# A change to a kernel

A Trainium2 kernel in raw Bass. Each change is traced through the code before it is run; then its result is given, and at the end why.

## The inputs

From the reference program:

~~~python
kernel_name = 'mk_adj_preln_d2_adj_r2_d24bcc'
_drawn_inputs = setup_inputs
def setup_inputs(seed: int=0):
    np.random.seed(seed)
    _w = jnp.asarray
    def _rec_inputs():
        import jax
        import jax.numpy as jnp
        _gk = jax.random.key(seed)
        x = -0.000929 + 1 * jax.random.normal(jax.random.fold_in(_gk, 1), (8192, 64), jnp.float32)
        _a = jax.random.bernoulli(jax.random.fold_in(_gk, 2), 0.000976562, (8192, 8192))
        _a = jnp.logical_or(_a, jnp.eye(8192, dtype=bool))
        _af = _a.astype(jnp.float32)
        _af = _af * jax.random.uniform(jax.random.fold_in(_gk, 3), (8192, 8192), jnp.float32, 0.05, 1)
        adj = _af
        return (x, adj)
    x, adj = _rec_inputs()
    def _L0_gnn_setup():
        import jax, jax.numpy as jnp
        import numpy as np
        P_DROP = 0.1
        key = jax.random.key(seed)
        k1, k2, k3 = jax.random.split(key, 3)
        N, D = (8192, 64)
        x = jax.random.normal(k1, (N, D), dtype=jnp.float32)
        adj = jax.random.uniform(k2, (N, N), dtype=jnp.float32)
        u = jax.random.uniform(k3, (N, D), dtype=jnp.float32)
        return {'x': x, 'adj': adj, 'u': u}
    _L0_gnn_all = _L0_gnn_setup()
    _L0_gnn_in = {k: v for k, v in _L0_gnn_all.items() if k in ('u',)}
    del _L0_gnn_all
    def _L1_gnn_setup():
        import jax, jax.numpy as jnp
        import numpy as np
        HOP = 2
        N = 8192
        HIDDEN = 64
        key = jax.random.key(seed)
        k1, k2, k3 = jax.random.split(key, 3)
        user_embs = jax.random.normal(k1, (N, HIDDEN), dtype=jnp.float32)
        adj = jax.random.uniform(k2, (N, N), dtype=jnp.float32)
        limit = float(np.sqrt(6.0 / (2 * HIDDEN + HIDDEN)))
        W = jax.random.uniform(k3, (HOP, 2 * HIDDEN, HIDDEN), dtype=jnp.float32, minval=-limit, maxval=limit)
        return {'user_embs': user_embs, 'adj': adj, 'W': W}
    _L1_gnn_all = _L1_gnn_setup()
    _L1_gnn_in = {k: v for k, v in _L1_gnn_all.items() if k in ('W',)}
    del _L1_gnn_all
    return {'x': x, 'adj': adj, 'L0_gnn_u': _L0_gnn_in['u'], 'L1_gnn_W': _L1_gnn_in['W']}
def setup_inputs(seed=0):
    import zlib
    import numpy as np
    out = dict(_drawn_inputs(seed))
    spreads = {}
    factors = {}
    for name, (base, spread) in spreads.items():
        noise = np.random.default_rng([zlib.crc32(name.encode()), seed]).standard_normal(out[name].shape)
        drawn = base * np.exp(spread * noise) if base else spread * noise
        out[name] = jnp.asarray(drawn.astype(out[name].dtype))
    for name, factor in factors.items():
        out[name] = (out[name] * factor).astype(out[name].dtype)
    return out
~~~

## The kernel

This version passes the check below. Parts that the changes do not touch are left out, as marked.

~~~python
from contextlib import ExitStack
import numpy as np
import concourse.bass as bass
from concourse import mybir
N, D = 8192, 64
P = 128
BLK = 512
NB = N // BLK
Q = BLK // P
KT = N // P
# ... lines 11 to 31 stand in the diff
            return ctx.enter_context(nc.sbuf_tensor(name, shape, dt))
        def bank(name, shape):
            return ctx.enter_context(nc.psum_tensor(name, shape, F32))
# ... lines 35 to 46 stand in the diff
        hs = sb("hs", [P, Q, D])
        h2s = sb("h2s", [P, Q, D])
        xs = sb("xs", [P, Q, D])
        xc = sb("xc", [P, Q, D])
        col = sb("col", [P, Q, D])
        ident = sb("ident", [P, P])
        eye2 = sb("eye2", [P, D])
        wa = sb("wa", [P, 2, D])
        wb = sb("wb", [D, 2, D])
        zeros = sb("zeros", [P, BLK], BF16)
        epsb = sb("epsb", [P, 1])
        st = sb("st", [P, 8, KT])
        psU = bank("psU", [P, BLK])
        psF = bank("psF", [P, BLK])
        psV = bank("psV", [P, BLK])
        psD1 = bank("psD1", [P, BLK])
        psD3 = bank("psD3", [P, BLK])
        psT = bank("psT", [D, BLK])
        psZ = bank("psZ", [P, Q * D])
# ... lines 66 to 74 stand in the diff
        a_var, a_std, a_x1, a_h1 = sem("a_var"), sem("a_std"), sem("a_x1"), sem("a_h1")
        b_hs, b_d1, b_T, b_hT, b_catlo, b_done, b_up, b_cat, b_fout = [sem(n) for n in (
            "b_hs", "b_d1", "b_T", "b_hT", "b_catlo", "b_done", "b_up", "b_cat", "b_fout")]
        b_z, b_h2s, b_h2, b_d3, b_d3out = [sem(n) for n in ("b_z", "b_h2s", "b_h2", "b_d3", "b_d3out")]
        b_col, b_under, b_added = sem("b_col"), sem("b_under"), sem("b_added")
        e_hs, e_T, e_hT, e_mm, e_cat, e_z, e_th, e_o, e_out = [sem(n) for n in (
            "e_hs", "e_T", "e_hT", "e_mm", "e_cat", "e_z", "e_th", "e_o", "e_out")]
        block = ctx.enter_context(nc.Block())
        def settle(eng):
# ... lines 84 to 119 stand in the diff
            with sp.Fori(1, NB) as i:
                for s in range(NB):
                    sp.wait_ge(slot_free[s % SLOTS], USES * i + s // SLOTS)
                    sp.dma_start(slot(s), adj[i * NB + s]).then_inc(slot_full[s % SLOTS], 16)
            def load(k, use, block):
                sp.wait_ge(slot_free[k], use)
                settle(sp)
                sp.dma_start(ring[:, k, :], block()).then_inc(slot_full[k], 16)
# ... lines 128 to 148 stand in the diff
                    with sp.If(b % 2 == 0):
# ... lines 150 to 168 stand in the diff
                nc.tensor.matmul(ps[:, :], zeros[:, 0:P], zeros[:, :], start=True, stop=False, skip_group_check=True)
            def one(ps, moving, h, start=False):
                for q in range(Q):
                    lo = D * (q % 2)
                    m = nc.tensor.matmul(ps[lo:lo + D, :], h(q), moving[:, q * BLK:(q + 1) * BLK],
                                         start=start and q < 2, stop=q >= Q - 2, skip_group_check=True)
                return m
            def two(ps, moving, h):
                for q in range(Q):
                    m = nc.tensor.matmul(ps[:, :], h(q), moving[:, q * BLK:(q + 1) * BLK],
                                         start=False, stop=q == Q - 1, skip_group_check=True)
                return m
            def left(j):
                return lambda q: H[:, Q * j + q, 0:D]
            def both(j):
                return lambda q: H[:, Q * j + q, :]
            def first_layer_rows():
                for q in range(Q):
                    c = slice(q * P, (q + 1) * P)
                    nc.tensor.matmul(psZ[:, q * D:(q + 1) * D], cat[:, c], eye2[:, :], start=True, stop=False)
                    m = nc.tensor.matmul(psZ[:, q * D:(q + 1) * D], fus[0:D, c], eye2[0:D, :], start=False, stop=True)
                m.then_inc(a_xp, 1)
            def transposes(src):
                for q in range(Q):
                    m = nc.tensor.transpose(psT[:, q * P:(q + 1) * P], src[:, q, :], ident[:, :])
                return m
            def weights(hop, cat=cat, hT=hT[:, 0, :]):
                for q in range(Q):
                    c = slice(q * P, (q + 1) * P)
                    nc.tensor.matmul(psZ[:, q * D:(q + 1) * D], cat[:, c], wa[:, hop, :], start=True, stop=False)
# ... lines 199 to 205 stand in the diff
                    pe.wait_ge(a_f_out, i)
                open_bank(psU)
# ... lines 208 to 215 stand in the diff
                        continue
                    if s == 0:
                        first_layer_rows()
                    pe.wait_ge(slot_full[s % SLOTS], 16 * (USES * i + s // SLOTS + 1))
                    with pe.If(i < s + 1):
                        one(psU, slot(s), left(s)).then_inc(slot_free[s % SLOTS], 1)
                    with pe.Else():
                        pe.wait_ge(a_h1, s + 1)
                        two(psF, slot(s), both(s)).then_inc(slot_free[s % SLOTS], 1)
# ... lines 225 to 230 stand in the diff
            pe.wait_ge(a_f_out, NB)
            first_layer_rows()
            fixed = lambda h: lambda q: h[:, q, :]
            def row_b(t, a=None, b=None):
                pe.wait_ge(b_fout, t + 1)
                open_bank(psF)
# ... lines 237 to 275 stand in the diff
                            pe.wait_ge(b_d3out, t)
                            pe.wait_ge(b_h2, t + 1)
                        with pe.If(b % 2 == 0):
                            one(ps, diag[:, 1 - last, :], fixed(h), start=True).then_inc(there, 1)
                        with pe.Else():
                            one(ps, diag[:, last, :], fixed(h), start=True).then_inc(there, 1)
                pe.wait_ge(b_cat, t + 1)
# ... lines 283 to 298 stand in the diff
                        pe.wait_ge(b_h2, NB + 1)
                    for q in range(Q):
                        lo = D * (q % 2)
                        x = nc.tensor.matmul(ps[lo:lo + D, :], left(1 - j)(q), ring[:, m, q * BLK:(q + 1) * BLK],
                                             start=j == 0 and q < 2, stop=j == 1 and q >= 2, skip_group_check=True)
                    x.then_inc(slot_free[m], 1)
                nc.tensor.matmul(ps[:, 0:1], zeros[:, 0:P], zeros[:, 0:1], start=False, stop=True,
                                 skip_group_check=True).then_inc(e_mm, 1)
            def turn_tail(r):
                pe.wait_ge(e_hT, r + 1)
                pe.wait_ge(e_hs, r + 1)
                settle(pe)
                transposes(hs).then_inc(e_T, 1)
            def out_tail(r, k):
                pe.wait_ge(e_cat, r + 3)
                pe.wait_ge(e_hT, r + 2)
                pe.wait_ge(e_th, r + 1)
# ... lines 316 to 337 stand in the diff
            out_tail(13, 1)
            turn_tail(15)
            out_tail(14, 0)
            out_tail(15, 1)
        @block.scalar
        def _(act):
            act.dma_start(ident[:, :], eye).then_inc(consts, 16)
            act.dma_start(eye2[0:D, :], eye[0:D, 0:D]).then_inc(consts, 16)
            act.dma_start(eye2[D:P, :], eye[0:D, 0:D]).then_inc(consts, 16)
# ... lines 347 to 355 stand in the diff
                nc.scalar.activation(cat[:, :], psU[:, :], ACT.Copy).then_inc(a_u_out, 1)
                act.wait_ge(a_var, i + 1)
                nc.scalar.activation(st[:, 2, 0:Q], st[:, 1, 0:Q], ACT.Sqrt, bias=epsb[:, 0:1],
                                     scale=1.0 / D).then_inc(a_std, 1)
            act.wait_ge(a_xp, NB)
            def row_b(t):
                act.wait_ge(b_T, t + 1)
                nc.scalar.activation(hT[:, 0, :], psT[:, :], ACT.Copy).then_inc(b_hT, 1)
                act.wait_ge(b_d1, t + 1)
                nc.scalar.activation(cat[0:D, :], psD1[0:D, :], ACT.Copy).then_inc(b_catlo, 1)
                act.wait_ge(b_h2, t + 1)
                act.wait_ge(b_d3, t + 1)
                act.wait_ge(b_z, t + 1)
                nc.scalar.activation(h2s[:, :, :], psZ[:, :].rearrange("p (q d) -> p q d", d=D),
                                     ACT.Tanh).then_inc(b_h2s, 1)
            with act.Fori(0, NB) as t:
                row_b(t)
# ... lines 373 to 380 left out
            act.sem_inc(e_hT, 1)
            act.sem_inc(e_th, 1)
            turn_tail(0, 0)
            with act.Fori(0, 7) as c:
                for k in range(1, 3):
                    r = 2 * c + k
                    turn_tail(r, k)
                    out_tail(r - 1)
            turn_tail(15, 1)
            out_tail(14)
            out_tail(15)
        @block.vector
        def _(dve):
            count = [0]
            def link(ins, base=0):
# ... lines 396 to 402 stand in the diff
                link(nc.vector.tensor_scalar(m, sum_, 1.0 / D, None, ALU.mult), base)
                link(nc.vector.tensor_tensor(xc, xin, wide(m), ALU.subtract), base)
                link(nc.vector.tensor_tensor(sq_, xc, xc, ALU.mult), base)
                nc.vector.tensor_reduce(var, sq_, AX.X, ALU.add).then_inc(var_sem, 1)
                dve.wait_ge(std_sem, var_value)
                link(nc.vector.reciprocal(r, std), base)
                link(nc.vector.tensor_scalar(m, var, 1.0 / D, EPS, ALU.mult, ALU.add), base)
                link(nc.vector.tensor_tensor(e, r, r, ALU.mult), base)
                link(nc.vector.tensor_tensor(e, e, m, ALU.mult), base)
                link(nc.vector.tensor_scalar(e, e, -0.5, 1.5, ALU.mult, ALU.add), base)
                link(nc.vector.tensor_tensor(r, r, e, ALU.mult), base)
                return nc.vector.scalar_tensor_tensor(h_out, xc, 0.0, wide(r), ALU.max, ALU.mult)
# ... lines 415 to 432 stand in the diff
                count[0] = 0
                base = base0 + per_row * i
                dve.wait_ge(a_done, i + 1)
                dve.wait_ge(a_part, i + 1)
                nc.vector.tensor_copy(fus, psF[:, :]).then_inc(a_f_out, 1)
                dve.wait_ge(a_xp, i + 1)
# ... lines 439 to 445 stand in the diff
            base0 += per_row * NB
            dve.wait_ge(a_h1, NB)
            dve.wait_ge(a_part, NB + 1)
            dve.sem_inc(b_fout, 1)
            dve.sem_inc(b_h2, 1)
            dve.sem_inc(b_added, 2)
            high = cat[D:P, :].unsqueeze(1)
            def end_row_b(t, first=False):
                own = bass.ds(NB - 1 - t, 1)
                dve.wait_ge(b_done, t + 1)
                settle(dve)
                nc.vector.tensor_tensor(high, psF[D:P, :].unsqueeze(1), part[D:P, own, :], ALU.add).then_inc(b_up, 1)
                nc.vector.tensor_copy(part[0:D, own, :], psF[0:D, :].unsqueeze(1)).then_inc(b_fout, 1)
                dve.wait_ge(b_up, t + 1)
                dve.wait_ge(b_d1, t + 1)
                nc.vector.tensor_tensor(high, psD1[D:P, :].unsqueeze(1), high, ALU.add).then_inc(b_cat, 1)
                if first:
                    dve.sem_inc(b_d3out, 1)
                else:
                    dve.wait_ge(b_d3, t + 1)
                    dve.wait_ge(b_fout, t + 1)
                    settle(dve)
                    before = bass.ds(NB - t, 1)
                    lo = part[0:D, before, :]
                    nc.vector.tensor_tensor(lo, psD3[0:D, :].unsqueeze(1), lo, ALU.add)
                    nc.vector.tensor_copy(part[D:P, before, :], psD3[D:P, :].unsqueeze(1)).then_inc(b_d3out, 1)
# ... lines 472 to 497 stand in the diff
                nc.vector.tensor_tensor(cat2[:, k % 2, :].unsqueeze(1), (psU, psV)[k % 2][:, :].unsqueeze(1),
                                        part[:, bass.ds(NB - 1 - r, 1), :], ALU.add).then_inc(e_cat, 1)
            def out_tail(r):
                dve.wait_ge(e_th, r + 2)
                settle(dve)
                rows = X[:, bass.ds(Q * (NB - 1) - Q * r, Q), :]
                nc.vector.tensor_tensor(rows, xs[:, :, :], rows, ALU.add).then_inc(e_o, 1)
            sum_tail(0, 0)
            dve.wait_ge(b_d3, NB + 1)
            nc.vector.tensor_tensor(part[0:D, 0, :], psD3[0:D, :], part[0:D, 0, :], ALU.add)
            nc.vector.tensor_copy(part[D:P, 0, :], psD3[D:P, :]).then_inc(b_d3out, 1)
            with dve.Fori(0, 7) as c:
                for k in range(1, 3):
                    r = 2 * c + k
                    sum_tail(r, k)
                    out_tail(r - 1)
            dve.wait_ge(b_d3out, NB + 1)
            dve.wait_ge(e_z, 14)
            nc.vector.tensor_copy(cat2[:, 1, :], part[:, 0, :]).then_inc(e_cat, 1)
            out_tail(14)
            out_tail(15)
        @block.gpsimd
        def _(pool):
            pool.sem_inc(a_part, 1)
            with pool.Fori(0, NB) as i:
                pool.wait_ge(a_f_out, i + 1)
                settle(pool)
                nc.gpsimd.tensor_copy(part[D:P, bass.ds(i, 1), :], fus[D:P, :].unsqueeze(1)).then_inc(a_part, 1)
# ... lines 526 to 551 stand in the diff
                pool.wait_ge(e_o, r + 2)
                settle(pool)
                pool.dma_start(out[NB - 1 - r], X[:, bass.ds(Q * (NB - 1) - Q * r, Q), :]
                               .rearrange("p q d -> p (q d)")).then_inc(e_out, 16)
            pool.wait_ge(b_d1, NB)
            nc.gpsimd.tensor_copy(hs[:, :, :], H[:, Q * (NB - 1):, 0:D]).then_inc(e_hs, 1)
            pool.wait_ge(b_h2, NB + 1)
            with pool.Fori(1, NB) as r:
                pool.wait_ge(e_T, r + 1)
                settle(pool)
                h2_of(r)
                store(r - 1)
            pool.wait_ge(e_o, NB + 1)
            pool.dma_start(out[0], X[:, 0:Q, :].rearrange("p q d -> p (q d)")).then_inc(e_out, 16)
            pool.wait_ge(e_out, 16 * NB)
def kernel(x, adj, L0_gnn_u, L1_gnn_W):
    import concourse.bacc as bacc
    from concourse.bass_utils import run_bass_kernel_spmd
    def tiles(a):
        return np.ascontiguousarray(np.asarray(a).reshape(KT, P, D).transpose(1, 0, 2)).reshape(P, KT * D)
    blocks = np.asarray(adj).reshape(NB, BLK, NB, Q, P).transpose(0, 2, 4, 3, 1)
    arrays = {
        "adj": np.ascontiguousarray(blocks).reshape(NB * NB, P, Q * BLK),
        "x": tiles(x),
        "u": tiles(L0_gnn_u),
        "w": np.ascontiguousarray(L1_gnn_W),
        "eye": np.eye(P, dtype=np.float32),
    }
    nc = bacc.Bacc("TRN2", target_bir_lowering=False, num_devices=1)
    ins = {k: nc.dram_tensor(f"{k}_dram", a.shape, F32, kind="ExternalInput").ap() for k, a in arrays.items()}
    out = nc.dram_tensor("out_dram", (NB, P, Q * D), F32, kind="ExternalOutput").ap()
    gnn_program(nc, ins["adj"], ins["x"], ins["u"], ins["w"], ins["eye"], out)
    r = run_bass_kernel_spmd(nc, [{f"{k}_dram": a for k, a in arrays.items()}], core_ids=[0])
    got = r.results[0]["out_dram"]
    return np.asarray(got).reshape(NB, P, Q, D).transpose(0, 2, 1, 3).reshape(N, D)
~~~

## The check

Each version is built for the chip and then run in the instruction-level simulator with its race detector on. The run must end, and the outputs must be finite and agree with the reference within bounds. A version can fail by a data race, a semaphore race, a deadlock, NaN or inf, wrong values, a read of memory that it has not written, or a refusal by the build. The simulator fills memory that was never written with NaN and refuses most reads of bytes that still belong to an earlier tile.

## Change 1, to the kernel above

~~~diff
--- before.py
+++ after.py
@@ -11,21 +11,43 @@
 SLOTS = 8
 USES = NB // SLOTS
 ITEMS = SLOTS // 2
-SETS = NB // ITEMS
+SETS = range(1, NB // ITEMS)
+SHORT = range(1, ITEMS + 1)
+PIECES = [1, 3, 4, 4, 4]
 EPS = 1e-5
 P_DROP = 0.1
-PRE = 4
-PT = KT // PRE
 F32 = mybir.dt.float32
 BF16 = mybir.dt.bfloat16
 ALU = mybir.AluOpType
 ACT = mybir.ActivationFunctionType
 AX = mybir.AxisListType
 def rows_in(a):
-    return ITEMS if a < SETS - 1 else ITEMS - 1
+    return ITEMS if a < SETS[-1] else ITEMS - 1
 def fours_before(a):
-    return sum(rows_in(c) * (c + 1) for c in range(a))
-ALL_FOURS = fours_before(SETS)
+    return sum(rows_in(c) * (c + 1) for c in SETS if c < a)
+def short_row(t):
+    place = sum(2 * r - 2 if r > 2 else r for r in SHORT if r < t)
+    number = sum(r - 2 for r in SHORT if 2 < r < t)
+    for s in range(t):
+        yield False, s, 0, place, None
+        place += 1
+        if s < t - 2:
+            yield True, s, 0, place, number
+            place += 1
+            number += 1
+SHORT_BLOCKS = 1 + max(x[3] for t in SHORT for x in short_row(t))
+SHORT_UNDER = 1 + max(x[4] for t in SHORT for x in short_row(t) if x[0])
+def long_row(a):
+    for q in range(a + 1):
+        for k in range(ITEMS):
+            place = SHORT_BLOCKS + SLOTS * (fours_before(a) + q) + 2 * k
+            yield False, ITEMS * q + k, max(0, k - ITEMS * (a - q)), place, None
+            yield (True, ITEMS * q + k, max(0, k + 2 - ITEMS * (a - q)), place + 1,
+                   SHORT_UNDER + ITEMS * (fours_before(a) + q) + k)
+B_BLOCKS = SHORT_BLOCKS + SLOTS * fours_before(SETS[-1] + 1)
+B_UNDER = SHORT_UNDER + ITEMS * fours_before(SETS[-1] + 1)
+def diag_buffer(t):
+    return 2 + t if t < 2 else t % 2
 def gnn_program(nc, adj, x, u, w, eye, out):
     with ExitStack() as ctx:
         def sb(name, shape, dt=F32):
@@ -35,12 +57,13 @@
         def sem(name):
             return ctx.enter_context(nc.semaphore(name))
         ring = sb("ring", [P, SLOTS, Q * BLK])
-        diag = sb("diag", [P, 2, Q * BLK])
+        diag = sb("diag", [P, 4, Q * BLK])
         H = sb("H", [P, KT, 2 * D])
         X = sb("X", [P, KT, D])
         part = sb("part", [P, NB + 1, BLK])
-        U_ = sb("U_", [P, PT * D])
-        sq = sb("sq", [P, PT * D])
+        per = BLK // D
+        U_ = part[:, 0:KT // per, :].rearrange("p i (t d) -> p (i t) d", d=D)
+        scratch = part[:, KT // per:KT // per + 2, :].rearrange("p i (t d) -> p (i t) d", d=D)
         cat2 = sb("cat2", [P, 2, BLK])
         cat, fus = cat2[:, 0, :], cat2[:, 1, :]
         hT = sb("hT", [D, 2, BLK])
@@ -66,9 +89,9 @@
         slot_full = [sem(f"slot_full{k}") for k in range(SLOTS)]
         slot_free = [sem(f"slot_free{k}") for k in range(SLOTS)]
         diag_full, consts = sem("diag_full"), sem("consts")
-        x_in = [sem(f"x_in{k}") for k in range(PRE)]
-        u_in = [sem(f"u_in{k}") for k in range(PRE)]
-        u_used, h0_ready, pre_var, pre_std = sem("u_used"), sem("h0_ready"), sem("pre_var"), sem("pre_std")
+        x_in = [sem(f"x_in{k}") for k in range(len(PIECES))]
+        u_in = [sem(f"u_in{k}") for k in range(len(PIECES))]
+        h0_ready, pre_var, pre_std = sem("h0_ready"), sem("pre_var"), sem("pre_std")
         zero_ready = sem("zero_ready")
         dchain, settled = sem("dchain"), sem("settled")
         a_done, a_u_out, a_f_out, a_part, a_xp = [sem(n) for n in ("a_done", "a_u_out", "a_f_out", "a_part", "a_xp")]
@@ -84,36 +107,31 @@
             eng.sem_inc(settled, 1)
         def slot(s):
             return ring[:, s % SLOTS, :]
-        def upper(eng, b, a, q, k, then, otherwise):
-            if q < a or k == 0:
-                return then()
-            with eng.If(b > k - 1):
+        def among(eng, b, a, least, then, otherwise):
+            if least == 0:
                 then()
-            with eng.Else():
+            elif least >= rows_in(a):
                 otherwise()
-        def under(eng, b, a, q, k, then, otherwise):
-            least = k + 2 - ITEMS * (a - q)
-            if least <= 0:
-                return then()
-            if least >= rows_in(a):
-                return otherwise()
-            with eng.If(b > least - 1):
-                then()
-            with eng.Else():
-                otherwise()
-        def fours(a, b):
-            return fours_before(a) + (a + 1) * b
+            else:
+                with eng.If(b > least - 1):
+                    then()
+                with eng.Else():
+                    otherwise()
+        def slot_use(place, a=None, b=None):
+            use = USES * NB + place // SLOTS
+            return place % SLOTS, use if a is None else use + (a + 1) * b
+        def number_of(number, a=None, b=None):
+            return number if a is None else number + ITEMS * (a + 1) * b
         @block.sync
         def _(sp):
-            for k in range(PRE):
-                sp.dma_start(X[:, k * PT:(k + 1) * PT, :],
-                             x[:, k * PT * D:(k + 1) * PT * D]).then_inc(x_in[k], 16)
-                if k >= 1:
-                    sp.wait_ge(u_used, k)
-                sp.dma_start(U_[:, :], u[:, k * PT * D:(k + 1) * PT * D]).then_inc(u_in[k], 16)
-                if k == 0:
-                    for s in range(SLOTS):
-                        sp.dma_start(slot(s), adj[s]).then_inc(slot_full[s], 16)
+            last = 0
+            for k, blocks in enumerate(PIECES):
+                lo, hi = Q * last, Q * (last + blocks)
+                sp.dma_start(X[:, lo:hi, :], x[:, lo * D:hi * D]).then_inc(x_in[k], 16)
+                sp.dma_start(U_[:, lo:hi, :], u[:, lo * D:hi * D]).then_inc(u_in[k], 16)
+                for s in range(last, min(last + blocks, SLOTS)):
+                    sp.dma_start(slot(s), adj[s]).then_inc(slot_full[s], 16)
+                last += blocks
             for s in range(SLOTS, NB):
                 sp.wait_ge(slot_free[s % SLOTS], s // SLOTS)
                 sp.dma_start(slot(s), adj[s]).then_inc(slot_full[s % SLOTS], 16)
@@ -128,21 +146,25 @@
             def skip(k, use):
                 sp.wait_ge(slot_free[k], use)
                 sp.sem_inc(slot_full[k], 16)
-            sp.dma_start(diag[:, 0, :], adj[NB * NB - 1]).then_inc(diag_full, 16)
-            for a in range(SETS):
+            sp.dma_start(diag[:, diag_buffer(0), :], adj[NB * NB - 1]).then_inc(diag_full, 16)
+            for t in SHORT:
+                for is_under, s, _, place, _ in short_row(t):
+                    m, use = slot_use(place)
+                    block_at = NB * (NB - 1 - s) + NB + 1 - t if is_under else NB * (NB - 1 - t) + NB - 1 - s
+                    sp.wait_ge(slot_free[m], use)
+                    sp.dma_start(ring[:, m, :], adj[block_at]).then_inc(slot_full[m], 16)
+                if t >= ITEMS:
+                    sp.wait_ge(b_d3, t)
+                sp.dma_start(diag[:, diag_buffer(t), :], adj[(NB + 1) * (NB - 1 - t)]).then_inc(diag_full, 16)
+            for a in SETS:
                 with sp.Fori(0, rows_in(a)) as b:
-                    for q in range(a + 1):
-                        use = USES * NB + fours(a, b) + q
-                        for k in range(ITEMS):
-                            s = ITEMS * q + k
-                            upper(sp, b, a, q, k,
-                                  lambda: load(2 * k, use, lambda: adj[NB * NB - 1 - s - NB * (ITEMS * a + 1) - NB * b]),
-                                  lambda: skip(2 * k, use))
-                            under(sp, b, a, q, k,
-                                  lambda: load(2 * k + 1, use, lambda: adj[nc.s_assert_within(
-                                      NB * (NB - 1 - s) + NB - ITEMS * a - b, 0, NB * NB - 1,
-                                      skip_runtime_bounds_check_because="only rows with b > 0 get here where a is 0")]),
-                                  lambda: skip(2 * k + 1, use))
+                    for is_under, s, least, place, _ in long_row(a):
+                        m, use = slot_use(place, a, b)
+                        among(sp, b, a, least,
+                              lambda: load(m, use, lambda: adj[
+                                  NB * (NB - 1 - s) + NB - ITEMS * a - b if is_under else
+                                  NB * NB - 1 - s - NB * (ITEMS * a + 1) - NB * b]),
+                              lambda: skip(m, use))
                     sp.wait_ge(b_d3, ITEMS * a + 1 + b)
                     settle(sp)
                     where = NB * NB - 1 - (NB + 1) * (ITEMS * a + 1) - (NB + 1) * b
@@ -150,19 +172,20 @@
                         sp.dma_start(diag[:, 1, :], adj[where]).then_inc(diag_full, 16)
                     with sp.Else():
                         sp.dma_start(diag[:, 0, :], adj[where]).then_inc(diag_full, 16)
-            def load_tail(r, j, use, row):
-                load((2 * r + j) % SLOTS, use, lambda: adj[NB * row + 1 - j])
-            base = USES * NB + ALL_FOURS
+            def load_tail(r, j, c, row):
+                m, use = slot_use(B_BLOCKS + 2 * r + j)
+                load(m, use + c, lambda: adj[NB * row + 1 - j])
             for j in range(2):
-                load_tail(0, j, base, NB - 1)
+                load_tail(0, j, 0, NB - 1)
             with sp.Fori(0, 3) as c:
-                for k in range(ITEMS):
+                for k in range(1, 1 + ITEMS):
                     for j in range(2):
-                        load_tail(1 + k, j, base + (1 + k) // ITEMS + c, NB - 2 - k - ITEMS * c)
+                        load_tail(k, j, c, NB - 1 - k - ITEMS * c)
             for j in range(2):
-                load_tail(13, j, base + 3, 2)
-            sp.wait_ge(slot_free[4], base + 3)
-            sp.dma_start(ring[:, 4, :], adj[NB]).then_inc(slot_full[4], 16)
+                load_tail(13, j, 0, 2)
+            m, use = slot_use(B_BLOCKS + 28)
+            sp.wait_ge(slot_free[m], use)
+            sp.dma_start(ring[:, m, :], adj[NB]).then_inc(slot_full[m], 16)
         @block.tensor
         def _(pe):
             def open_bank(ps):
@@ -199,7 +222,6 @@
                     m = nc.tensor.matmul(psZ[:, q * D:(q + 1) * D], hT[:, c], wb[:, hop, :], start=False, stop=True)
                 return m
             pe.wait_ge(zero_ready, 1)
-            pe.wait_ge(consts, 16 * 6)
             def row_a(i, first):
                 if not first:
                     pe.wait_ge(a_u_out, i)
@@ -208,8 +230,7 @@
                 open_bank(psF)
                 for s in range(NB):
                     if first:
-                        if s % (NB // PRE) == 0:
-                            pe.wait_ge(h0_ready, s // (NB // PRE) + 1)
+                        pe.wait_ge(h0_ready, 1 + sum(s >= sum(PIECES[:k + 1]) for k in range(len(PIECES))))
                         pe.wait_ge(slot_full[s % SLOTS], 16 * (s // SLOTS + 1))
                         m = one(psU, slot(s), left(s))
                         m.then_inc(slot_free[s % SLOTS], 1)
@@ -225,6 +246,7 @@
                 nc.tensor.matmul(psU[:, 0:1], zeros[:, 0:P], zeros[:, 0:1], start=False, stop=True,
                                  skip_group_check=True).then_inc(a_done, 1)
             row_a(0, True)
+            pe.wait_ge(consts, 16 * 6)
             with pe.Fori(1, NB) as i:
                 row_a(i, False)
             pe.wait_ge(a_u_out, NB)
@@ -237,39 +259,48 @@
                 pe.wait_ge(b_hs, t + 1)
                 settle(pe)
                 transposes(hs).then_inc(b_T, 1)
-                for q in range(0 if a is None else a + 1):
-                    use = USES * NB + fours(a, b) + q
-                    for k in range(ITEMS):
-                        s = ITEMS * q + k
-                        item = ITEMS * (fours(a, b) + q) + k
-                        def pass_slot(m):
-                            pe.wait_ge(slot_full[m], 16 * use + 16)
-                            pe.sem_inc(slot_free[m], 1)
-                        def right():
-                            pe.wait_ge(slot_full[2 * k], 16 * use + 16)
-                            pe.wait_ge(b_h2, s + 2)
-                            two(psF, ring[:, 2 * k, :], both(NB - 1 - s)).then_inc(slot_free[2 * k], 1)
-                        def below():
-                            if k == 0:
-                                pe.wait_ge(b_col, t)
-                            pe.wait_ge(slot_full[2 * k + 1], 16 * use + 16)
-                            pe.wait_ge(b_added, item + 1)
-                            m = one((psU, psV)[k % 2], ring[:, 2 * k + 1, :], fixed(col), start=True)
-                            m.then_inc(slot_free[2 * k + 1], 1)
-                            nc.tensor.matmul((psU, psV)[k % 2][:, 0:1], zeros[:, 0:P], zeros[:, 0:1], start=False, stop=True,
-                                             skip_group_check=True).then_inc(b_under, 1)
-                        def none_below():
-                            pe.wait_ge(b_added, item + 2)
-                            pe.sem_inc(b_under, 1)
-                            pass_slot(2 * k + 1)
-                        upper(pe, b, a, q, k, right, lambda: pass_slot(2 * k))
-                        under(pe, b, a, q, k, below, none_below)
+                rows = long_row(a) if a else short_row(t) if t else ()
+                seen = False
+                for is_under, s, least, place, number in rows:
+                    m, use = slot_use(place, a, b)
+                    full = 16 * use + 16
+                    def right():
+                        pe.wait_ge(slot_full[m], full)
+                        pe.wait_ge(b_h2, s + 2)
+                        two(psF, ring[:, m, :], both(NB - 1 - s)).then_inc(slot_free[m], 1)
+                    def below():
+                        if not seen:
+                            pe.wait_ge(b_col, t - 2)
+                        pe.wait_ge(slot_full[m], full)
+                        pe.wait_ge(b_added, nth + 1)
+                        ps = (psU, psV)[number % 2]
+                        one(ps, ring[:, m, :], fixed(col), start=True).then_inc(slot_free[m], 1)
+                        nc.tensor.matmul(ps[:, 0:1], zeros[:, 0:P], zeros[:, 0:1], start=False, stop=True,
+                                         skip_group_check=True).then_inc(b_under, 1)
+                    def none_below():
+                        pe.wait_ge(b_added, nth + 2)
+                        pe.sem_inc(b_under, 1)
+                        pass_slot()
+                    def pass_slot():
+                        pe.wait_ge(slot_full[m], full)
+                        pe.sem_inc(slot_free[m], 1)
+                    if is_under:
+                        nth = number_of(number, a, b)
+                        among(pe, b, a, least, below, none_below)
+                        seen = seen or least == 0
+                    else:
+                        among(pe, b, a, least, right, pass_slot)
                 nc.tensor.matmul(psF[:, 0:1], zeros[:, 0:P], zeros[:, 0:1], start=False, stop=True,
                                  skip_group_check=True).then_inc(b_done, 1)
                 pe.wait_ge(diag_full, 16 * t + 16)
                 if a is None:
-                    one(psD1, diag[:, 0, :], fixed(hs), start=True).then_inc(b_d1, 1)
-                    pe.sem_inc(b_d3, 1)
+                    one(psD1, diag[:, diag_buffer(t), :], fixed(hs), start=True).then_inc(b_d1, 1)
+                    if t == 0:
+                        pe.sem_inc(b_d3, 1)
+                    else:
+                        pe.wait_ge(b_d3out, t)
+                        pe.wait_ge(b_h2, t + 1)
+                        one(psD3, diag[:, diag_buffer(t - 1), :], fixed(h2s), start=True).then_inc(b_d3, 1)
                 else:
                     for last, (ps, h, there) in enumerate(((psD1, hs, b_d1), (psD3, h2s, b_d3))):
                         if last:
@@ -283,16 +314,16 @@
                 pe.wait_ge(b_catlo, t + 1)
                 pe.wait_ge(b_hT, t + 1)
                 weights(0).then_inc(b_z, 1)
-            row_b(0)
-            for a in range(SETS):
+            for t in (0, *SHORT):
+                row_b(t)
+            for a in SETS:
                 with pe.Fori(0, rows_in(a)) as b:
                     row_b(b + ITEMS * a + 1, a, b)
-            base = USES * NB + ALL_FOURS
-            def row_tail(r, k, use):
+            def row_tail(r, k, c):
                 ps = (psU, psV)[k % 2]
                 for j in range(2):
-                    m = (2 * k + j) % SLOTS
-                    pe.wait_ge(slot_full[m], 16 * use + 16)
+                    m, use = slot_use(B_BLOCKS + 2 * k + j)
+                    pe.wait_ge(slot_full[m], 16 * (use + c) + 16)
                     if j == 0:
                         pe.wait_ge(e_cat, r + 1)
                     else:
@@ -316,22 +347,23 @@
                 settle(pe)
                 weights(1, cat2[:, k % 2, :], hT[:, k % 2, :]).then_inc(e_z, 1)
             pe.sem_inc(e_T, 1)
-            row_tail(0, 0, base)
+            row_tail(0, 0, 0)
             turn_tail(0)
             pe.wait_ge(b_d3out, NB)
             one(psD3, diag[:, (NB - 1) % 2, :], fixed(h2s), start=True).then_inc(b_d3, 1)
             with pe.Fori(0, 3) as c:
                 for k in range(1, 1 + ITEMS):
                     r = ITEMS * c + k
-                    row_tail(r, k, c + base + k // ITEMS)
+                    row_tail(r, k, c)
                     turn_tail(r)
                     out_tail(r - 1, k - 1)
-            row_tail(13, 1, base + 3)
+            row_tail(13, 1, 3)
             turn_tail(13)
             out_tail(12, 0)
-            pe.wait_ge(slot_full[4], 16 * (base + 4))
+            m, use = slot_use(B_BLOCKS + 2 * 14)
+            pe.wait_ge(slot_full[m], 16 * use + 16)
             pe.wait_ge(e_cat, 14 + 1)
-            one(psU, ring[:, 4, :], left(0), start=True).then_inc(slot_free[4], 1)
+            one(psU, ring[:, m, :], left(0), start=True).then_inc(slot_free[m], 1)
             nc.tensor.matmul(psU[:, 0:1], zeros[:, 0:P], zeros[:, 0:1], start=False, stop=True,
                              skip_group_check=True).then_inc(e_mm, 1)
             turn_tail(14)
@@ -347,9 +379,12 @@
             act.dma_start(wa[0:D, :, :], w[:, 0:D, :].rearrange("k r c -> r k c")).then_inc(consts, 16)
             act.dma_start(wa[D:P, :, :], w[:, 0:D, :].rearrange("k r c -> r k c")).then_inc(consts, 16)
             act.dma_start(wb[:, :, :], w[:, D:2 * D, :].rearrange("k r c -> r k c")).then_inc(consts, 16)
-            for k in range(PRE):
+            last = 0
+            for k, blocks in enumerate(PIECES):
+                lo, hi = Q * last, Q * (last + blocks)
+                last += blocks
                 act.wait_ge(pre_var, k + 1)
-                nc.scalar.activation(st[:, 2, k * PT:(k + 1) * PT], st[:, 1, k * PT:(k + 1) * PT],
+                nc.scalar.activation(st[:, 2, lo:hi], st[:, 1, lo:hi],
                                      ACT.Sqrt, bias=epsb[:, 0:1], scale=1.0 / D).then_inc(pre_std, 1)
             with act.Fori(0, NB) as i:
                 act.wait_ge(a_done, i + 1)
@@ -396,7 +431,7 @@
                 count[0] += 1
                 ins.then_inc(dchain, 1)
                 dve.wait_ge(dchain, base + count[0])
-            def norm(xin, xc, sq_, n, k0, base, var_sem, var_value, std_sem, h_out, last_sem):
+            def norm(xin, xc, sq_, n, k0, base, var_sem, var_value, std_sem, h_out):
                 sum_, var, std, r, e, m = (st[:, j, k0:k0 + n] for j in range(6))
                 wide = lambda a: a.unsqueeze(2).broadcast_to((P, n, D))
                 link(nc.vector.tensor_reduce(sum_, xin, AX.X, ALU.add), base)
@@ -415,18 +450,18 @@
             nc.vector.memset(zeros[:, :], 0.0).then_inc(zero_ready, 1)
             link(nc.vector.memset(epsb[:, :], EPS))
             link(nc.vector.memset(st[:, :, :], 0.0))
-            for k in range(PRE):
-                a, b = k * PT, (k + 1) * PT
-                u3 = U_[:, :].rearrange("p (t d) -> p t d", d=D)
-                s3 = sq[:, :].rearrange("p (t d) -> p t d", d=D)
+            last = 0
+            for k, blocks in enumerate(PIECES):
+                lo, hi = Q * last, Q * (last + blocks)
+                last += blocks
+                h0, s3 = H[:, lo:hi, 0:D], scratch[:, 0:hi - lo, :]
                 dve.wait_ge(x_in[k], 16)
-                link(norm(X[:, a:b, :], H[:, a:b, 0:D], s3, PT, a, 0, pre_var, k + 1, pre_std, H[:, a:b, 0:D], None))
+                link(norm(X[:, lo:hi, :], h0, s3, hi - lo, lo, 0, pre_var, k + 1, pre_std, h0))
                 dve.wait_ge(u_in[k], 16)
-                link(nc.vector.tensor_scalar(s3, u3, float(np.float32(P_DROP)), float(np.float32(1.0) / np.float32(1.0 - P_DROP)),
-                                             ALU.is_ge, ALU.mult))
-                dve.sem_inc(u_used, 1)
-                nc.vector.tensor_tensor(H[:, a:b, 0:D], H[:, a:b, 0:D], s3, ALU.mult).then_inc(h0_ready, 1)
-            dve.wait_ge(h0_ready, PRE)
+                link(nc.vector.tensor_scalar(s3, U_[:, lo:hi, :], float(np.float32(P_DROP)),
+                                             float(np.float32(1.0) / np.float32(1.0 - P_DROP)), ALU.is_ge, ALU.mult))
+                nc.vector.tensor_tensor(h0, h0, s3, ALU.mult).then_inc(h0_ready, 1)
+            dve.wait_ge(h0_ready, len(PIECES))
             base0 = count[0]
             per_row = 12
             with dve.Fori(0, NB) as i:
@@ -439,7 +474,7 @@
                 rows = X[:, bass.ds(Q * i, Q), :]
                 link(nc.vector.tensor_tensor(xs[:, :, :], psZ[:, :].rearrange("p (q d) -> p q d", d=D), rows, ALU.add), base)
                 link(norm(xs[:, :, :], xc[:, :, :], h2s[:, :, :], Q, 0, base, a_var, i + 1, a_std,
-                          H[:, bass.ds(Q * i, Q), D:2 * D], None), base)
+                          H[:, bass.ds(Q * i, Q), D:2 * D]), base)
                 settle(dve)
                 nc.vector.tensor_copy(rows, xs[:, :, :]).then_inc(a_h1, 1)
                 assert count[0] == per_row
@@ -472,26 +507,32 @@
                 dve.wait_ge(b_h2s, t + 1)
                 settle(dve)
                 nc.vector.tensor_copy(H[:, bass.ds(Q * (NB - 1) - Q * t, Q), 0:D], h2s[:, :, :]).then_inc(b_h2, 1)
+            def sums(t, a=None, b=None):
+                for is_under, s, least, _, number in long_row(a) if a else short_row(t):
+                    if not is_under:
+                        continue
+                    nth = number_of(number, a, b)
+                    def add():
+                        dve.wait_ge(b_under, nth + 1)
+                        dve.wait_ge(b_added, nth + 1)
+                        nc.vector.tensor_tensor(part[:, NB - 1 - s, :], (psU, psV)[number % 2][:, :],
+                                                part[:, NB - 1 - s, :], ALU.add).then_inc(b_added, 1)
+                    def no_add():
+                        dve.wait_ge(b_under, nth + 1)
+                        dve.sem_inc(b_added, 1)
+                    among(dve, b, a, least, add, no_add)
             end_row_b(0, True)
-            for a in range(SETS):
+            for t in SHORT:
+                sums(t)
+                end_row_b(t)
+            for a in SETS:
                 with dve.Fori(0, rows_in(a)) as b:
-                    for q in range(a + 1):
-                        for k in range(ITEMS):
-                            s = ITEMS * q + k
-                            item = ITEMS * (fours(a, b) + q) + k
-                            def add():
-                                dve.wait_ge(b_under, item + 1)
-                                dve.wait_ge(b_added, item + 1)
-                                nc.vector.tensor_tensor(part[:, NB - 1 - s, :], (psU, psV)[k % 2][:, :],
-                                                        part[:, NB - 1 - s, :], ALU.add).then_inc(b_added, 1)
-                            def no_add():
-                                dve.wait_ge(b_under, item + 1)
-                                dve.sem_inc(b_added, 1)
-                            under(dve, b, a, q, k, add, no_add)
-                    end_row_b(b + ITEMS * a + 1)
+                    t = b + ITEMS * a + 1
+                    sums(t, a, b)
+                    end_row_b(t)
             dve.sem_inc(e_cat, 2)
             dve.sem_inc(e_o, 1)
-            dve.wait_ge(b_added, 2 + ITEMS * ALL_FOURS)
+            dve.wait_ge(b_added, 2 + B_UNDER)
             def sum_tail(r, k):
                 dve.wait_ge(e_mm, r + 1)
                 settle(dve)
@@ -526,26 +567,22 @@
             pool.wait_ge(a_part, NB + 1)
             pool.wait_ge(a_h1, NB)
             nc.gpsimd.tensor_copy(hs[:, :, :], H[:, Q * (NB - 1):, D:2 * D]).then_inc(b_hs, 1)
-            def h2_of_column(a, b):
-                first = nc.s_assert_within(Q * (NB - ITEMS * a) - Q * b, 0, Q * (NB - 1),
-                                           skip_runtime_bounds_check_because="only rows with b > 1 get here where a is 0")
-                pool.wait_ge(b_under, ITEMS * fours(a, b))
-                pool.wait_ge(b_h2, b + ITEMS * a + 1)
+            def row_b(t, seen):
+                pool.wait_ge(b_d1, t)
                 settle(pool)
-                nc.gpsimd.tensor_copy(col[:, :, :], H[:, bass.ds(first, Q), 0:D]).then_inc(b_col, 1)
-            for a in range(SETS):
+                nc.gpsimd.tensor_copy(hs[:, :, :], H[:, bass.ds(Q * (NB - 1) - Q * t, Q), D:2 * D]).then_inc(b_hs, 1)
+                if seen is None:
+                    return
+                if not isinstance(seen, int) or seen > 0:
+                    pool.wait_ge(b_under, seen)
+                pool.wait_ge(b_h2, t)
+                settle(pool)
+                nc.gpsimd.tensor_copy(col[:, :, :], H[:, bass.ds(Q * (NB + 1) - Q * t, Q), 0:D]).then_inc(b_col, 1)
+            for t in SHORT:
+                row_b(t, next((number for is_under, _, _, _, number in short_row(t) if is_under), None))
+            for a in SETS:
                 with pool.Fori(0, rows_in(a)) as b:
-                    t = b + ITEMS * a + 1
-                    pool.wait_ge(b_d1, t)
-                    settle(pool)
-                    nc.gpsimd.tensor_copy(hs[:, :, :], H[:, bass.ds(Q * (NB - 1) - Q * t, Q), D:2 * D]).then_inc(b_hs, 1)
-                    if a:
-                        h2_of_column(a, b)
-                    else:
-                        with pool.If(b > 1):
-                            h2_of_column(a, b)
-                        with pool.Else():
-                            pool.sem_inc(b_col, 1)
+                    row_b(b + ITEMS * a + 1, number_of(SHORT_UNDER + ITEMS * fours_before(a), a, b))
             def h2_of(r):
                 nc.gpsimd.tensor_copy(hs[:, :, :], H[:, bass.ds(Q * (NB - 1) - Q * r, Q), 0:D]).then_inc(e_hs, 1)
             def store(r):
~~~

### Trace

1. Diff, hunk by hunk.
- Constants: `SETS` becomes range(1, 4), `SHORT` 1..4, `PIECES` [1,3,4,4,4]; `short_row`, `long_row` and `diag_buffer` are added.
- Buffers: `diag` goes from 2 to 4 blocks; `U_` and the scratch become views of `part`; `sq` and `u_used` go.
- Helpers: `among`, `slot_use`, `number_of`.
- Sync: loads by pieces, rows 1..4 unrolled, `diag` loads of early rows without a wait, tail slots renumbered.
- Tensor: `consts` wait moved, `h0_ready` counts, row B bodies, `psD3` for early rows, tail.
- Scalar and vector: pieces, `sums`. Gpsimd: `col` copies only from row 3.

2. Space, in bytes per partition: ring 65536, diag 32768, H 32768, X 16384, part 34816, cat2 4096, hT 4096, five [4,64] tiles 5120, ident 512, eye2 256, wa 512, wb 512, zeros 1024, epsb 4, st 2048. The sum is 200452, against about 212992 usable. More than 12 KB remain.

3. Does `part` still hold u when someone else writes it? `U_` is blocks 0..7 (64 tiles), scratch blocks 8..9 (16 tiles, the largest piece). The first other writer is Pool's `part[D:P, i]`, after `a_f_out >= i + 1`. DVE raises that after `dve.wait_ge(h0_ready, len(PIECES))`, the last product, and each read of `U_` is in a `link`. The left-over lower halves are overwritten by `tensor_copy(part[0:D, own, :], ...)` before any add reads them. Those bytes are safe.

4. Scratch reuse between pieces: the product reads `s3`, and the next piece writes it only after several linked DVE instructions. VectorE's queue is strict FIFO, and the next `norm` starts with a linked reduce, mult and subtract, each of which waits for its own completion before the square writes `s3`. By the Trainium skill a next Vector op does not start until the pipe has emptied, unless it is one not held; the chained waits put three completed operations in between.

5. Preamble counts. PE waits 1 at s=0, 2 at 1..3, 3 at 4..7, 4 at 8..11, 5 at 12..15, which matches the cumulative 1,4,8,12,16. `row_a(0, True)` reaches `continue` before `first_layer_rows`, so no constant is needed before the moved `consts` wait; `open_bank` uses only zeros. Ring loads cover slots 0, 1..3, 4..7 and then none.

6. Ring places. Row 1: place 0. Row 2: 1,2. Row 3: 3..6 with under-block number 0 at place 4. Row 4: 7..12 with numbers 1,2. So `SHORT_BLOCKS` = 13 and `SHORT_UNDER` = 3. `fours_before` gives 0, 8, 20, 32 for 1..4. Row 5 starts at place 13: slot 5, use 32+1; k=1's under-block is place 16, slot 0, use 34. Each further b adds (a+1) uses, equal to 8(a+1) places. Phase A leaves 2·16=32 frees per slot, so the base agrees. `B_BLOCKS` = 269; tail row 13 is loaded at place 295 (slot 7, use 32+36), and PE's `row_tail(13, 1, 3)` computes place 271 plus 3, slot 7, 33+3=36. Equal. The last block is place 297 on both sides.

7. Conditions: a right block exists for k <= b at q=a, and `least` = k. An under block needs s < t-2, hence b >= k+2-4(a-q). Both agree, and SP, PE and DVE use the same generator, so the skip branches pair up.

8. Under banks: numbers 0,1,2, then 3 onward alternate `psU`/`psV`, and a row adds a multiple of 4. With `b_added` preset to 2, `b_added >= nth + 1` says the add two back has finished. `col`: Pool makes its first copy for t=3, PE waits `b_col >= 1`; for t=4 Pool waits `b_under >= 1`; for t=5 it waits 3. `H` index 4(17-t) is row t-2, ready at `b_h2 >= t`. These close.

9. Early `psD3`: at t=0 PE increments `b_d3` to 1. At t=1 it waits `b_d3out >= 1` (DVE's first row) and `b_h2 >= 2` (preset 1 plus row 0), then reads `diag` buffer 2 and `h2s`. DVE waits `b_d3 >= 2`, then adds into block 15. No cycle appears.

10. Diag buffers: t = 0,1,2,3,4 use 2,3,0,1,0. Row 4's overwrite of buffer 0 waits `b_d3 >= 4`, which follows row 3's read of `diag_buffer(2)` = 0. Row 5 uses buffer 1 after `b_d3 >= 5`. No buffer is overwritten early.

11. But is `diag_full` still sound? All these DMAs do `.then_inc(diag_full, 16)`. PE waits `pe.wait_ge(diag_full, 16 * t + 16)`, so 16 at t=0, 32 at t=1. The removed discipline was `sp.wait_ge(b_d3, ...)` before each next diag load: `b_d3` came after PE's own wait, so only one diag DMA was ever in flight. Now `if t >= ITEMS:` leaves t=1,2,3 without it.

12. What else might order them? After diag 0, SP waits `slot_free[0] >= 32`, loads place 0, then issues diag 1. That free comes from phase A's last row at s=8 and says nothing of diag 0. Row 2 waits slots 1 and 2 at use 32; row 3 waits slots 3..6 at use 32. All are phase A frees. Thus diag 0..3 can all be in flight before PE runs row 0 of phase B, with no SP wait on `diag_full`.

13. Sharing a queue does not help. The Trainium skill states that completion is not FIFO per issuing engine, and that with two DMAs in flight on one semaphore a wait for the first multiple can pass on the later DMA's increments. Here `diag_full >= 16` may be met by parts of diag 1 while diag 0 has not landed; likewise 32 and 48. Only t=3's wait of 64 covers all four. The kernel elsewhere keeps one semaphore per in-flight load (`x_in[k]`, `u_in[k]`, `slot_full[k]`), or waits only for the whole sum (`consts`, `e_out`).

14. Consequence: `one(psD1, diag[:, diag_buffer(t), :], ...)` at t=0 is not ordered after its own load. The byte race is behind a wait that different increments can meet, so the ambiguous wait is the primary fault.

15. Forecast: indexing, space and dependency cycles hold. The fault is the shared `diag_full` with up to four loads outstanding, on every schedule in terms of ordering. A semaphore race is expected first; an unordered read of `diag` is the same fault under another name. A pass would need the detector to treat loads of one queue as completing in order.

Verdict before the run: it fails with a semaphore race (chance of passing: 17 in 100).

### Result

The version failed with a semaphore race.

~~~text
SemaphoreRace: PE (I-1733) waits for semaphore $116 diag_full >= 16, which can be met by SP (I-225) (incremented it to 16) and also by SP (I-242) (incremented it to 64): on hardware the wait may pass after either.
~~~

## Trying a fix

Steps 11 to 13 found this fault. I-225 is the load of row 0, which takes `diag_full` to 16. I-242 takes it to 64, four increments of 16, so it is row 3's load. Rows 0 to 3 each need a semaphore; later loads stay one at a time.

~~~diff
--- before.py
+++ after.py
@@ -90,4 +90,5 @@
         slot_free = [sem(f"slot_free{k}") for k in range(SLOTS)]
         diag_full, consts = sem("diag_full"), sem("consts")
+        diag_early = [sem(f"diag_early{t}") for t in range(ITEMS)]
         x_in = [sem(f"x_in{k}") for k in range(len(PIECES))]
         u_in = [sem(f"u_in{k}") for k in range(len(PIECES))]
@@ -147,5 +148,5 @@
                 sp.wait_ge(slot_free[k], use)
                 sp.sem_inc(slot_full[k], 16)
-            sp.dma_start(diag[:, diag_buffer(0), :], adj[NB * NB - 1]).then_inc(diag_full, 16)
+            sp.dma_start(diag[:, diag_buffer(0), :], adj[NB * NB - 1]).then_inc(diag_early[0], 16)
             for t in SHORT:
                 for is_under, s, _, place, _ in short_row(t):
@@ -156,5 +157,6 @@
                 if t >= ITEMS:
                     sp.wait_ge(b_d3, t)
-                sp.dma_start(diag[:, diag_buffer(t), :], adj[(NB + 1) * (NB - 1 - t)]).then_inc(diag_full, 16)
+                sp.dma_start(diag[:, diag_buffer(t), :], adj[(NB + 1) * (NB - 1 - t)]).then_inc(
+                    diag_early[t] if t < ITEMS else diag_full, 16)
             for a in SETS:
                 with sp.Fori(0, rows_in(a)) as b:
@@ -293,5 +295,8 @@
                 nc.tensor.matmul(psF[:, 0:1], zeros[:, 0:P], zeros[:, 0:1], start=False, stop=True,
                                  skip_group_check=True).then_inc(b_done, 1)
-                pe.wait_ge(diag_full, 16 * t + 16)
+                if a is None and t < ITEMS:
+                    pe.wait_ge(diag_early[t], 16)
+                else:
+                    pe.wait_ge(diag_full, 16 * t - 16 * (ITEMS - 1))
                 if a is None:
                     one(psD1, diag[:, diag_buffer(t), :], fixed(hs), start=True).then_inc(b_d1, 1)
~~~

Each early wait now has one DMA that can meet it. `diag_full` starts at row 4, waits for 16 there and for 192 at row 15, equal to its twelve loads. Each of those loads follows `b_d3 >= t`, hence PE's previous diagonal wait. Four more semaphores fit among 256 and no buffer moves. The remaining risk is a second fault in the new row bodies or ring counts; the recounts close, so a pass is likely. Chance of passing: 83 in 100.

The patched version passed the check.

The pass confirms the split: rows 0 to 3 wait for 16 on their own counts, and `diag_full` serves twelve loads held one at a time. The patched version was not run on a chip. It cures the fault and gives up no overlap. "Rows 0 to 3 each need a semaphore" asks one too many: row 3's load could stay on `diag_full`, since row 4's follows `b_d3 >= 4`, after PE's wait for row 3.

## Why change 1 failed

A wait must not be meetable by different increments: on a count that several DMAs in flight share, only the full sum shows that any one has landed. This is the Trainium skill's account of DMA completion, and it reports stale reads on trn2 from such sharing. Before the change, `sp.wait_ge(b_d3, ITEMS * a + 1 + b)` stood before each later load, and `b_d3` rose only after PE's own wait.

The trace in hindsight. Steps 11 to 13 decided it and hold: the removed one-in-flight order, the `slot_free` waits that reach back only to the first phase, and the shared count. Step 15's doubt, whether the wait or the read of `diag` is reported, is settled by the message for the wait. The patched version leaves the ring places, the `part` views and the early `psD3` rows unchanged, so its pass supports steps 3 to 10 in the simulator only.

To carry over. When a change adds buffers and drops the wait that kept one DMA in flight, recount how many DMAs on that semaphore can be outstanding at each wait; a wait for less than their full sum needs a semaphore of its own, or an order that holds the loads that it does not count until it has passed or until those that it counts have landed.
